# A change to a kernel

A Trainium2 kernel in Tile for eight cores. Each change is traced through the code before it is run; then its result is given, and at the end why.

## The inputs

From the reference program:

~~~python
kernel_name = 'mk_seq_postln_d1_jaxref_r4_b1a3d0'
~~~

The reference program's inputs, by name, type and shape, before any split over the cores:

~~~text
L0_attn_x: bfloat16 [4, 2048, 256]
L0_attn_norm_w: bfloat16 [256]
L0_attn_in_proj_w: bfloat16 [1024, 256]
L0_attn_out_proj_w: bfloat16 [256, 512]
L0_attn_conv_w_f: bfloat16 [512, 1, 4]
L0_attn_conv_b_f: bfloat16 [512]
L0_attn_xproj_w_f: bfloat16 [48, 512]
L0_attn_dtproj_w_f: bfloat16 [512, 16]
L0_attn_dtproj_b_f: bfloat16 [512]
L0_attn_A_log_f: bfloat16 [512, 16]
L0_attn_D_f: bfloat16 [512]
L0_attn_conv_w_b: bfloat16 [512, 1, 4]
L0_attn_conv_b_b: bfloat16 [512]
L0_attn_xproj_w_b: bfloat16 [48, 512]
L0_attn_dtproj_w_b: bfloat16 [512, 16]
L0_attn_dtproj_b_b: bfloat16 [512]
L0_attn_A_log_b: bfloat16 [512, 16]
L0_attn_D_b: bfloat16 [512]
L0_ffn_gate_w: bfloat16 [10, 256]
L0_ffn_gate_b: bfloat16 [10]
L0_ffn_expert_w: bfloat16 [8, 256, 256]
L0_ffn_expert_b: bfloat16 [8, 256]
~~~

## The kernel

This version passes the check below. Lines that stand in the diff are not repeated here, as marked.

~~~python
import concourse.bass as bass
import concourse.tile as tile
from concourse import mybir
F32 = mybir.dt.float32
BF = mybir.dt.bfloat16
HF = mybir.dt.float16
FR = mybir.dt.float32r
ALU = mybir.AluOpType
ACT = mybir.ActivationFunctionType
PSUM = bass.MemoryType.PSUM
DRAM = bass.MemoryType.DRAM
CH = [4, 4, 4, 4]
NC = len(CH)
C0 = [sum(CH[:i]) for i in range(NC)]
TM = max(CH) * 128
KM = max(CH)
NB = 16
G = 4
N = 16
EPS = 1e-5
def input_shard_spec():
    return {"L0_attn_x": (("core_a", "core_b"), None, None)}
def kernel(tc, ins, outs):
    from contextlib import ExitStack
    with ExitStack() as es:
        es.enter_context(tc.manual_schedule())
        _body(tc, ins, outs, es)
def _body(tc, ins, outs, es):
    nc = tc.nc
    V, S, P_, T_, Y = nc.vector, nc.scalar, nc.gpsimd, nc.tensor, nc.sync
    i_ = {k[len("L0_"):]: v for k, v in ins.items()}
    x = i_["attn_x"]
    out = outs[0]
    def pool(name, bufs=1, space=None):
        kw = {} if space is None else {"space": space}
        return es.enter_context(tc.tile_pool(name=name, bufs=bufs, **kw))
# ... lines 37 to 45 stand in the diff
    xb = [wp.tile([128, 256], BF, name=f"xb{j}") for j in range(NB)]
    def load_x(j):
        off = dirv * (128 * (15 - 2 * j)) + 128 * j
# ... lines 49 to 55 stand in the diff
            src = i_["attn_" + nm + f]
            if nm in names:
                nd = len(src.shape)
                if nd == 3:
                    src = src.rearrange("(p g) a k -> p (g a k)", g=4)
                elif nd == 2:
                    src = src.rearrange("(p g) k -> p (g k)", g=4)
                else:
# ... lines 64 to 70 stand in the diff
    Y.dma_start(out=inw[0][:], in_=i_["attn_in_proj_w"][0:512, :].rearrange("(p g) c -> p g c", g=4))
    Y.dma_start(out=nw[:], in_=i_["attn_norm_w"].rearrange("(h p) -> p h", h=2))
    for j in range(CH[0]):
        load_x(j)
# ... lines 75 to 81 stand in the diff
    ew = wp.tile([128, 2, 8, 256], BF, name="ew")
    zt = wp.tile([128, 512], HF, name="zt")
    dbd = dr.tile([KM, 128, 16, 128], HF, name="dbd")
    def late_loads0():
        for q in range(4):
            Y.dma_start(out=dbd[:, :, q * 4:q * 4 + 4, :].rearrange("k p n t -> p k (n t)"), in_=zt[:].unsqueeze(1).to_broadcast([128, KM, 512]))
    def late_loads():
        Y.dma_start(out=opw[:], in_=i_["attn_out_proj_w"].rearrange("(h p) d -> p h d", h=2))
        for j in range(CH[0], NB):
            load_x(j)
        Y.dma_start(out=gw[:], in_=i_["ffn_gate_w"][:, :])
        Y.dma_start(out=gb[:], in_=i_["ffn_gate_b"].rearrange("(a n) -> a n", a=1))
        Y.dma_start(out=eb[:], in_=i_["ffn_expert_b"][:, :])
        for h in range(2):
            Y.dma_start(out=ew[:, h], in_=i_["ffn_expert_w"][:, h * 128:(h + 1) * 128, :].rearrange("e p h -> p e h"))
    S.preload_act_table_set("natural_log_exp_and_others")
    epsT = wp.tile([128, 1], F32, name="epsT")
    V.memset(epsT[:], EPS)
    V.memset(zt[:], 0.0)
    onesw = wp.tile([128, 128], BF, name="onesw")
    V.memset(onesw[:], 1.0)
    I = wp.tile([128, 128], BF, name="I")
    J = wp.tile([128, 128], BF, name="J")
    P_.affine_select(out=I[:], in_=onesw[:], pattern=[[-1, 128]], compare_op=ALU.is_equal, fill=0.0, base=0, channel_multiplier=1)
    P_.affine_select(out=J[:], in_=onesw[:], pattern=[[1, 128]], compare_op=ALU.is_equal, fill=0.0, base=-127, channel_multiplier=1)
    for s, f in enumerate("fb"):
        load_small(P_, s, f, ("conv_b_", "dtproj_b_"))
    for s, f in enumerate("fb"):
        load_small(P_, s, f, ("A_log_", "D_", "dtproj_w_"))
    for q in range(14):
        wm = pm.tile([128, 512], F32, name="m")
        T_.matmul(wm[:], lhsT=zt[:, 0:128], rhs=zt[:], start=True, stop=True)
    tab = wp.tile([128, 8], F32, name="tab")
    V.memset(tab[:], 0.0)
    V.memset(tab[:, 1::2], 1.0)
    dsel = wp.tile([128, 2], F32, name="dsel")
    V.tensor_copy(dsel[:, 1:2], tab[:, bass.ds(pid, 1)])
    V.tensor_scalar(out=dsel[:, 0:1], in0=dsel[:, 1:2], scalar1=-1.0, scalar2=1.0, op0=ALU.mult, op1=ALU.add)
    def select(dst, a, b, tmp):
        n = a.shape[0]
        V.tensor_scalar(out=tmp, in0=a, scalar1=dsel[:n, 0:1], scalar2=None, op0=ALU.mult)
        V.scalar_tensor_tensor(out=dst, in0=b, scalar=dsel[:n, 1:2], in1=tmp, op0=ALU.mult, op1=ALU.add)
    Pm = wp.tile([128, 128], BF, name="Pm")
    tmpP = wp.tile([128, 128], BF, name="tmpP")
    select(Pm[:], I[:], J[:], tmpP[:])
    ws = wp.tile([128, KW], F32, name="ws")
    tmpW = wp.tile([128, KW], F32, name="tmpW")
    select(ws[:, 0:16], wfb[:, 0, 0:16], wfb[:, 1, 0:16], tmpW[:, 0:16])
    cw = ws[:, 0:16]
    cb_ = ws[:, 16:20]
    db_ = ws[:, 20:24]
# ... lines 133 to 139 stand in the diff
                S.activation(dcw[:, g, k, :], I[:], ACT.Copy, scale=cw[:, g * 4 + k:g * 4 + k + 1])
            else:
                V.tensor_scalar(out=dcw[:, g, k, :], in0=I[:], scalar1=cw[:, g * 4 + k:g * 4 + k + 1], scalar2=None, op0=ALU.mult)
    V.tensor_copy(nwf[:], nw[:])
    xps = wp.tile([48, 512], BF, name="xps")
    tmpX = wp.tile([48, 512], BF, name="tmpX")
    A = wp.tile([128, 64], F32, name="A")
    wsb = wp.tile([128, 64], BF, name="wsb")
    xpT = wp.tile([128, 4, 64], BF, name="xpT")
    dtT = wp.tile([16, 4, 128], BF, name="dtT")
    cwt = wp.tile([128, 2, 4, 4, 128], HF, name="cwt")
    IR = wp.tile([128, 128], FR, name="IR")
    JR = wp.tile([128, 128], FR, name="JR")
    P2 = wp.tile([128, 128], BF, name="P2")
    dD = wp.tile([128, 4, 128], BF, name="dD")
    zw = wp.tile([128, 2, 4, 128], HF, name="zw")
    opT = wp.tile([128, 4, 256], FR, name="opT")
    gT = wp.tile([128, 2, 10], BF, name="gT")
    def w_conv():
        for g in range(G):
            for h in range(2):
                ps = pm.tile([128, 4, 128], F32, name="m")
                T_.matmul(ps[:], lhsT=inw[0][:, g, h * 128:(h + 1) * 128], rhs=dcw[:, g], start=True, stop=True)
                if h:
                    S.activation(cwt[:, h, :, g, :], ps[:], ACT.Copy, scale=nwf[:, h:h + 1])
                else:
                    V.tensor_scalar(out=cwt[:, h, :, g, :], in0=ps[:], scalar1=nwf[:, h:h + 1], scalar2=None, op0=ALU.mult)
    def w_x():
        select(xps[:], xpw[:, 0, :], xpw[:, 1, :], tmpX[:])
        select(ws[:, 24:KW], wfb[:, 0, 24:KW], wfb[:, 1, 24:KW], tmpW[:, 24:KW])
        V.tensor_copy(wsb[:], ws[:, 92:156])
        V.memset(xpT[:], 0.0)
        psx = pm.tile([128, 4, 64], F32, name="m")
        xv = xps[:].rearrange("e (p g) -> e g p", g=4)
        for g in range(G):
            T_.matmul(psx[:, g, 0:48], lhsT=xv[:, g, :], rhs=I[0:48, 0:48], start=True, stop=True)
        V.tensor_copy(xpT[:, :, 0:16], psx[:, :, 0:16])
        V.tensor_copy(xpT[:, :, 32:64], psx[:, :, 16:48])
        psd = pm.tile([16, 4, 128], F32, name="m")
        for g in range(G):
# ... lines 180 to 186 stand in the diff
    def late_weights():
        for h in range(2):
            ps = pm.tile([128, 4, 128], F32, name="m")
# ... lines 190 to 196 stand in the diff
            for k in range(2):
# ... lines 198 to 213 stand in the diff
        S.preload_act_table_set("natural_log_exp_and_others")
    def rstd(dst, var, scale, tmp):
        S.activation(tmp, var, ACT.Ln, bias=epsT[:], scale=scale)
        S.activation(dst, tmp, ACT.Exp, scale=-0.5)
    def rms(c):
        nb = CH[c]
        T = nb * 128
        d = st[c]
        ss = tp.tile([128, 8], F32, name="ss")
        sq = tp.tile([128, 256], BF, name="sq")
# ... lines 224 to 251 stand in the diff
        ps = pm.tile([128, 512], F32, name="m")
        q = 0
        for k in range(4):
# ... lines 255 to 287 stand in the diff
        d = st[c]
        xd = d["xd"] = tp.tile([64, TM], HF, name="xd")
# ... lines 290 to 301 stand in the diff
                load_c(c, n)
            d["db"] = [cp.tile([128, KM, 4, 128], HF, name=f"db{q}") for q in range(2)]
            bt = d["bt"] = tp.tile([128, 8, 16], F32, name="bt", bufs=1)
            ps = pm.tile([128, 8, 64], F32, name="m")
            for k in range(nb):
                T_.matmul(ps[:, k, :], lhsT=xd[:, k * 128:(k + 1) * 128], rhs=I[0:64, 0:64], start=True, stop=True)
            V.tensor_copy(bt[:, :nb, :], ps[:, :nb, 32:48])
        if True:
            base = dbd[:]
            for k in range(nb):
                dst = bass.AP(tensor=base.tensor, offset=base.offset + k * 128 * 2048, ap=[[128, 16], [2049, 128]])
                Y.dma_start(out=dst, in_=xd[32:48, k * 128:(k + 1) * 128])
# ... lines 314 to 326 stand in the diff
        Y.dma_start(out=t[:, :nb], in_=dbd[:nb, :, q * 4:q * 4 + 4, :].rearrange("k p n t -> p k n t"))
        st[c]["db"].append(t)
    def bdiag0(c, n):
        d = st[c]
        bt = d["bt"]
        t = d["db"][n // 4]
        nb = CH[c]
        if n >= 8:
            return
        if n % 4 != 3:
            for k in range(nb):
                V.tensor_scalar(out=t[:, k, n % 4, :], in0=I[:], scalar1=bt[:, k, n:n + 1], scalar2=None, op0=ALU.mult)
# ... lines 339 to 352 stand in the diff
        d = st[c]
# ... lines 354 to 383 stand in the diff
            (recv,) = cc.sems
            inc = cc.remote_dma_broadcast_einops(ev[:], src, remote_sem=recv, repeat="R p k f -> S R p k f")
            cc.wait_inc(recv, inc, acquire=[ev[:]])
# ... lines 387 to 406 stand in the diff
        j = C0[c] + k
        q = 0
        if first:
            T_.matmul(ps, lhsT=P2[:], rhs=xb[j][:], start=not pre, stop=False, skip_group_check=True)
            T_.matmul(ps, lhsT=JR[:], rhs=part[j], start=False, stop=False, skip_group_check=True)
        for g in gs:
            T_.matmul(ps, lhsT=d["yg"][g][:, k * 128:(k + 1) * 128], rhs=opT[:, g, :], start=False, stop=(last and g == gs[-1]), skip_group_check=True)
    def ln_apply(src, ps, ks, outs_, nm, tail):
# ... lines 415 to 431 stand in the diff
            else:
                S.activation(outs_[q], ps[q], ACT.Identity, scale=rs[:, q:q + 1], bias=nm_[:, q:q + 1])
    def post(c, tail):
        d = st[c]
# ... lines 436 to 471 stand in the diff
        ex = tp.tile([128, KM, 8], F32, name="ex", bufs=1)
# ... lines 473 to 481 stand in the diff
        V.tensor_scalar(out=den[:, :nb], in0=den[:, :nb], scalar1=1e-37, scalar2=None, op0=ALU.max)
        V.reciprocal(den[:, :nb], den[:, :nb])
# ... lines 484 to 494 stand in the diff
            T_.matmul(po, lhsT=wT[:, k, :], rhs=eb[:], start=True, stop=False, skip_group_check=True)
            for h in range(2):
                T_.matmul(po[:, h * 128:(h + 1) * 128], lhsT=xT[:, k, h, :], rhs=I[:], start=False, stop=False, skip_group_check=True)
            for e in range(8):
                T_.matmul(po, lhsT=I[:], rhs=ts[e][:], start=False, stop=(e == 7), skip_group_check=True)
        prev = None
        for k0 in range(0, nb, 2):
            m = min(2, nb - k0)
# ... lines 503 to 534 stand in the diff
        BK = 128 * 256
        for r in range(8):
            b = r // 2
            if r % 2 == 0:
                o0 = b * L + BK * b0
                src = ev[r]
            else:
                o0 = b * L + BK * (15 - b0 - nblk + 1)
# ... lines 543 to 642 stand in the diff
~~~

## The check

Each version is built for the chip and then run in the instruction-level simulator with its race detector on. The run must end, and the outputs must be finite and agree with the reference within bounds. A version can fail by a data race, a semaphore race, a deadlock, NaN or inf, wrong values, a read of memory that it has not written, or a refusal by the build. The simulator fills memory that was never written with NaN and refuses most reads of bytes that still belong to an earlier tile. Tile gives a tile its slot at its first write; tiles of one tag take their slots in the order in which the code first writes them, while other ready work may be reordered; a deadlock over slots is found when the kernel is built. The race detector takes semaphore waits and drains, with what follows from them, as order. Queue order serves between TensorE's matmuls and transposes, except in the row-tile case below; on another engine it does not order a compute instruction's write after an earlier compute instruction's read, whatever the distance. It also counts as data races, when nothing orders them, two engines on one PSUM bank and 32-partition quadrant, reads included; two matmuls from different row tiles of one tiling mode into one bank and quadrant; and two Pool instructions in which different Q7 cores both read or both write the same 16 partitions, the cores being counted from each operand's start partition. A wait on an engine's compute instruction covers its earlier compute instructions. Most reads of SBUF or PSUM bytes last written under another tensor's name are refused, padding included.

## Change 1, to the kernel above

~~~diff
--- before.py
+++ after.py
@@ -37,9 +37,9 @@
     wp = pool("w")
     cp = pool("c")
     tp = pool("t", 2)
-    pb = pool("pb", 3, PSUM)
+    pb = pool("pb", 2, PSUM)
     py = pool("py", 2, PSUM)
-    pm = pool("pm", 3, PSUM)
+    pm = pool("pm", 2, PSUM)
     dr = pool("dr", 1, DRAM)
     pid = nc.partition_id()
     dirv = pid % 2
@@ -49,7 +49,7 @@
         Y.dma_start(out=xb[j][:], in_=x[0, bass.ds(off, 128), :])
     KW = 16 + 4 + 4 + 64 + 4 + 64
     wfb = wp.tile([128, 2, KW], BF, name="wfb")
-    inw = [tp.tile([128, 4, 256], BF, name=f"inw{q}", tag="a", bufs=8) for q in range(2)]
+    inw = [tp.tile([128, 4, 256], BF, name=f"inw{q}", tag="a", bufs=5) for q in range(2)]
     def load_small(eng, s, f, names):
         o = 0
         for nm, w in (("conv_w_", 16), ("conv_b_", 4), ("dtproj_b_", 4), ("A_log_", 64), ("D_", 4), ("dtproj_w_", 64)):
@@ -64,7 +64,7 @@
                     src = src.rearrange("(p g) -> p g", g=4)
                 eng.dma_start(out=wfb[:, s, o:o + w], in_=src)
             o += w
-    xpw = tp.tile([48, 2, 512], BF, name="xpw", tag="a", bufs=8)
+    xpw = tp.tile([48, 2, 512], BF, name="xpw", tag="a", bufs=5)
     nw = wp.tile([128, 2], BF, name="nw")
     for s, f in enumerate("fb"):
         load_small(Y, s, f, ("conv_w_",))
@@ -75,7 +75,7 @@
     for s, f in enumerate("fb"):
         Y.dma_start(out=xpw[:, s, :], in_=i_["attn_xproj_w_" + f][:, :])
     Y.dma_start(out=inw[1][:], in_=i_["attn_in_proj_w"][512:1024, :].rearrange("(p g) c -> p g c", g=4))
-    opw = tp.tile([128, 2, 512], BF, name="opw", tag="a", bufs=8)
+    opw = tp.tile([128, 2, 512], BF, name="opw", tag="a", bufs=5)
     gw = wp.tile([10, 256], BF, name="gw")
     gb = wp.tile([1, 10], BF, name="gb")
     eb = wp.tile([8, 256], BF, name="eb")
@@ -133,7 +133,7 @@
     Al = ws[:, 24:88]
     Dv = ws[:, 88:92]
     nwf = wp.tile([128, 2], F32, name="nwf")
-    dcw = tp.tile([128, 4, 4, 128], BF, name="dcw", tag="h", bufs=4)
+    dcw = tp.tile([128, 4, 4, 128], BF, name="dcw", tag="h", bufs=3)
     for g in range(G):
         for k in range(4):
             if g == 3:
@@ -180,7 +180,7 @@
             T_.matmul(psd[:, g, :], lhsT=wsb[:, g * 16:(g + 1) * 16], rhs=I[:], start=True, stop=True)
         V.tensor_copy(dtT[:], psd[:])
         S.activation(A[:], Al, ACT.Exp)
-        V.tensor_scalar(out=A[:], in0=A[:], scalar1=-1.0, scalar2=None, op0=ALU.mult)
+        V.tensor_scalar(out=A[:], in0=A[:], scalar1=-1.0, scalar2=-1e-24, op0=ALU.mult, op1=ALU.min)
         for g in range(G):
             V.tensor_scalar(out=dD[:, g, :], in0=I[:], scalar1=Dv[:, g:g + 1], scalar2=None, op0=ALU.mult)
         V.tensor_copy(IR[:], I[:])
@@ -190,7 +190,8 @@
             for g in range(G):
                 T_.matmul(ps[:, g, :], lhsT=inw[1][:, g, h * 128:(h + 1) * 128], rhs=I[:], start=True, stop=True)
             S.activation(zw[:, h], ps[:], ACT.Copy, scale=nwf[:, h:h + 1])
-            yield
+            yield 0.5
+    def late_weights2():
         ov = opw[:].rearrange("p h (q g) -> p h g q", g=4)
         for gg in range(2):
             ps = pm.tile([128, 2, 256], F32, name="m")
@@ -198,16 +199,18 @@
                 for h in range(2):
                     T_.matmul(ps[:, k, h * 128:(h + 1) * 128], lhsT=ov[:, h, gg * 2 + k, :], rhs=I[:], start=True, stop=True)
             S.activation(opT[:, gg * 2:gg * 2 + 2, :], ps[:], ACT.Copy, scale=0.5)
-            yield
+            yield 0.5
         ps = pm.tile([128, 2, 10], F32, name="m")
         for h in range(2):
             T_.matmul(ps[:, h, :], lhsT=gw[:, h * 128:(h + 1) * 128], rhs=I[0:10, 0:10], start=True, stop=True)
         S.activation(gT[:], ps[:], ACT.Copy)
         S.activation(P2[:], Pm[:], ACT.Copy, scale=2.0)
         S.activation(JR[:], J[:], ACT.Copy)
-        yield
+        yield 0.5
     st = [dict() for _ in range(NC)]
     state = wp.tile([128, G, N], F32, name="state")
+    dec2 = [wp.tile([128, G, N], F32, name=f"dec{q}") for q in range(2)]
+    ent = wp.tile([128, G, N], FR, name="ent")
     xtail = wp.tile([128, 2, 3], HF, name="xtail")
     V.memset(xtail[:], 0.0)
     def lnexp():
@@ -224,28 +227,34 @@
         for k in range(nb):
             S.activation(sq[:], xb[C0[c] + k][:], ACT.Square, accum_out=ss[:, k:k + 1])
             if k % 2:
-                yield
+                yield 0.3
         rs = tp.tile([128, 8], F32, name="rs")
         rstd(rs[:, :nb], ss[:, :nb], 1.0 / 256, tp.tile([128, 8], F32, name="rt")[:, :nb])
-        yield
+        xss = []
+        for k in range(nb):
+            xs = tp.tile([128, 256], HF, name="xs", bufs=4)
+            xss.append(xs)
+            if c == 0:
+                V.tensor_scalar(out=xs[:], in0=xb[C0[c] + k][:], scalar1=rs[:, k:k + 1], scalar2=None, op0=ALU.mult)
+            else:
+                S.activation(xs[:], xb[C0[c] + k][:], ACT.Copy, scale=rs[:, k:k + 1])
+        yield 1.2
         xn = d["xn"] = tp.tile([128, 2, 3 + TM], HF, name="xn", bufs=1)
         S.activation(xn[:, :, 0:3], xtail[:], ACT.Copy)
+        pss = []
         for k0 in range(0, nb, 2):
-            m = min(2, nb - k0)
             ps = pm.tile([128, 2, 2, 128], F32, name="m")
-            for k in range(m):
-                xs = tp.tile([128, 256], HF, name="xs", bufs=3)
-                if c == 0:
-                    V.tensor_scalar(out=xs[:], in0=xb[C0[c] + k0 + k][:], scalar1=rs[:, k0 + k:k0 + k + 1], scalar2=None, op0=ALU.mult)
-                else:
-                    S.activation(xs[:], xb[C0[c] + k0 + k][:], ACT.Copy, scale=rs[:, k0 + k:k0 + k + 1])
+            pss.append(ps)
+            for k in range(2):
                 for h in range(2):
-                    T_.matmul(ps[:, h, k, :], lhsT=xs[:, h * 128:(h + 1) * 128], rhs=Pm[:], start=True, stop=True)
-            yield
-            S.activation(xn[:, :, 3 + k0 * 128:3 + (k0 + m) * 128].rearrange("p h (k t) -> p h k t", k=m), ps[:, :, 0:m, :], ACT.Copy)
+                    T_.matmul(ps[:, h, k, :], lhsT=xss[k0 + k][:, h * 128:(h + 1) * 128], rhs=Pm[:], start=True, stop=True)
+            yield 0.3
+        yield 0.7
+        for k0 in range(0, nb, 2):
+            S.activation(xn[:, :, 3 + k0 * 128:3 + (k0 + 2) * 128].rearrange("p h (k t) -> p h k t", k=2), pss[k0 // 2][:], ACT.Copy)
         if c + 1 < NC:
             S.activation(xtail[:], xn[:, :, T:T + 3], ACT.Copy)
-        yield
+        yield 1.0
     def conv_mm(c, g):
         T = CH[c] * 128
         xn = st[c]["xn"]
@@ -255,33 +264,62 @@
             for h in range(2):
                 T_.matmul(ps[:, :T], lhsT=cwt[:, h, k, g, :], rhs=xn[:, h, k:k + T], start=(q == 0), stop=(q == 7))
                 q += 1
+                if q == 4:
+                    yield 0.55
         return ps
-    def conv_act(c, g, ps):
+    def conv0():
+        for g in range(G):
+            m = conv_mm(0, g)
+            ps = None
+            while ps is None:
+                try:
+                    next(m)
+                except StopIteration as e:
+                    ps = e.value
+            xc = tp.tile([128, TM], HF, name="xc", bufs=8)
+            st[0].setdefault("xc", []).append(xc)
+            S.activation(xc[:], ps[:], ACT.Silu, bias=cb_[:, g:g + 1])
+    def z_mm(c, g):
         T = CH[c] * 128
-        xc = tp.tile([128, TM], HF, name="xc", bufs=8)
-        st[c].setdefault("xc", []).append(xc)
-        S.activation(xc[:, :T], ps[:, :T], ACT.Silu, bias=cb_[:, g:g + 1])
-    def conv(c):
-        pss = []
-        for g in range(3):
-            pss.append(conv_mm(c, g))
-            yield
-        for g in range(3):
-            conv_act(c, g, pss[g])
-        conv_act(c, 3, conv_mm(c, 3))
-    def zproj(c):
-        T = CH[c] * 128
-        d = st[c]
-        xn = d["xn"]
-        d["sz"] = []
+        xn = st[c]["xn"]
+        ps = pm.tile([128, 512], F32, name="m")
+        for h in range(2):
+            T_.matmul(ps[:, :T], lhsT=zw[:, h, g, :], rhs=xn[:, h, 3:3 + T], start=(h == 0), stop=(h == 1))
+        sz = tp.tile([128, TM], HF, name="sz", bufs=8)
+        st[c].setdefault("sz", []).append(sz)
+        return sz, ps
+    def conv_z(c):
+        xcs = []
+        if c:
+            prev = None
+            for g in range(G):
+                ps = yield from conv_mm(c, g)
+                if prev is not None:
+                    S.activation(prev[0][:], prev[1][:], ACT.Copy)
+                xc = tp.tile([128, TM], HF, name="xc", bufs=8)
+                xcs.append(xc)
+                prev = (xc, ps)
+                yield 0.55
+            S.activation(prev[0][:], prev[1][:], ACT.Copy)
+        zs = []
         for g in range(G):
-            sz = tp.tile([128, TM], HF, name="sz", bufs=8)
-            d["sz"].append(sz)
-            ps = pm.tile([128, 512], F32, name="m")
-            for h in range(2):
-                T_.matmul(ps[:, :T], lhsT=zw[:, h, g, :], rhs=xn[:, h, 3:3 + T], start=(h == 0), stop=(h == 1))
-            S.activation(sz[:, :T], ps[:, :T], ACT.Silu)
+            sz, ps = z_mm(c, g)
+            yield 0.45
+            if g < 2:
+                S.activation(sz[:], ps[:], ACT.Copy)
+                ps = sz
+            zs.append((sz, ps))
+        yield 0.4
+        for sz, ps in zs[2:]:
+            S.activation(sz[:], ps[:], ACT.Silu)
+        for g, xc in enumerate(xcs):
+            S.activation(xc[:], xc[:], ACT.Silu, bias=cb_[:, g:g + 1])
+        for sz, ps in zs[:2]:
+            S.activation(sz[:], ps[:], ACT.Silu)
+        if c:
+            st[c]["xc"] = xcs
         lnexp()
+        yield (3.2 if c < 2 or C0[c - 2] >= 8 else 1.0)
     def xproj(c):
         nb = CH[c]
         T = nb * 128
@@ -290,12 +328,13 @@
         ps = pm.tile([64, 512], F32, name="m")
         for g in range(G):
             T_.matmul(ps[:, :T], lhsT=xpT[:, g, :], rhs=d["xc"][g][:, :T], start=(g == 0), stop=(g == G - 1))
+        yield 0.8
         S.activation(xd[:, :T], ps[:, :T], ACT.Copy)
-        yield
+        yield 0.8
         cd = dr.tile([16, TM], HF, name=f"cd{c}")
         Y.dma_start(out=cd[:, :T], in_=xd[48:64, :T])
         d["cd"] = cd
-        d["cb"] = []
+        d["cbp"] = []
         d["db"] = []
         if c == 0:
             for n in range(0, N, 2):
@@ -314,13 +353,13 @@
         if c == 0:
             for q in range(2, 4):
                 load_b(c, q)
-        yield
+        yield 0.2
     def load_c(c, n):
         T = CH[c] * 128
         d = st[c]
         cbt = cp.tile([128, 2, TM], HF, name=f"cb{n}")
         Y.dma_start(out=cbt[:, :, :T], in_=d["cd"][n:n + 2, :T].partition_broadcast(128))
-        d["cb"] += [cbt[:, 0, :], cbt[:, 1, :]]
+        d["cbp"].append(cbt)
     def load_b(c, q):
         nb = CH[c]
         t = cp.tile([128, KM, 4, 128], HF, name=f"db{q}")
@@ -339,14 +378,16 @@
         else:
             P_.affine_select(out=t[:, :nb, n % 4, :], in_=bt[:, :nb, n:n + 1].to_broadcast([128, nb, 128]),
                              pattern=[[0, nb], [-1, 128]], compare_op=ALU.is_equal, fill=0.0, base=0, channel_multiplier=1)
-    def dt(c, g):
-        T = CH[c] * 128
-        d = st[c]
+    def a0(c):
+        if c:
+            for g in range(G):
+                S.activation(dec2[c % 2][:, g, :], A[:, g * 16:(g + 1) * 16], ACT.Exp, scale=st[c]["dl"][g][:, 0:1])
+    def dt_mm(c, g):
         dl = tp.tile([128, TM], F32, name="dl", bufs=8)
-        d.setdefault("dl", []).append(dl)
+        st[c].setdefault("dl", []).append(dl)
         ps = pm.tile([128, 512], F32, name="m")
-        T_.matmul(ps[:, :T], lhsT=dtT[:, g, :], rhs=d["xd"][0:16, :T], start=True, stop=True)
-        S.activation(dl[:, :T], ps[:, :T], ACT.Softplus, bias=db_[:, g:g + 1])
+        T_.matmul(ps[:], lhsT=dtT[:, g, :], rhs=st[c]["xd"][0:16, :], start=True, stop=True)
+        return ps
     def ut(c, g):
         nb = CH[c]
         T = nb * 128
@@ -354,30 +395,46 @@
         u = tp.tile([128, TM], BF, name="u")
         eng = V if c == 0 or g == 1 else P_
         eng.tensor_tensor(u[:, :T], d["dl"][g][:, :T], d["xc"][g][:, :T], ALU.mult)
-        yield
+        (V if c == 0 else P_).memset(d["dl"][g][:, 0:1], 1e28)
+        yield 0.5
         ps = pm.tile([128, 8, 128], BF, name="m")
         for k in range(nb):
             T_.transpose(ps[:, k, :], u[:, k * 128:(k + 1) * 128], I[:])
-        yield
+        yield 0.5
         t = tp.tile([128, KM, 128], BF, name="ut", bufs=8)
         d.setdefault("ut", []).append(t)
         S.activation(t[:, :nb, :], ps[:, :nb, :], ACT.Copy)
-        yield
+        yield 0.5
     def prologue(c):
         yield from rms(c)
-        yield from conv(c)
-        zproj(c)
-        yield
+        yield from conv_z(c)
+        if c >= 2 and C0[c - 2] < 8:
+            yield from outproj(c - 2)
         yield from xproj(c)
+        ps = []
         for g in range(G):
-            dt(c, g)
+            p = dt_mm(c, g)
+            yield 0.35
+            if g < 2:
+                S.activation(st[c]["dl"][g][:], p[:], ACT.Copy)
+                p = st[c]["dl"][g]
+            ps.append(p)
+        yield 0.3
+        for g in (2, 3, 0, 1):
+            S.activation(st[c]["dl"][g][:], ps[g][:], ACT.Softplus, bias=db_[:, g:g + 1])
         lnexp()
-        yield
-        for g in range(G):
-            yield from ut(c, g)
+        a0(c)
+        yield 2.3
+        yield from uts(c, [0, 1])
+    def uts(c, gs):
+        gens = [ut(c, g) for g in gs]
+        for _ in range(3):
+            for q in gens:
+                next(q, None)
+                yield 0.3
+            yield 0.5
     groups = [list(range(8))]
     part = [None] * NB
-    snd = [wp.tile([128, CH[c], 256], FR, name=f"snd{c}") for c in range(NC) if C0[c] < 8]
     def gather(src, nblk, name, dt_):
         ev = dr.tile([8, 128, nblk, 256], dt_, name=name)
         with tc.collective(replica_groups=groups, shared_outs=[ev[:]], sems=1) as cc:
@@ -387,20 +444,29 @@
         return ev
     def outproj(c):
         d = st[c]
+        d["ev"] = []
+        for k0 in range(0, CH[c], 2):
+            pss = []
+            for k in (k0, k0 + 1):
+                ps = pm.tile([128, 256], F32, name="m")
+                pss.append(ps)
+                for g in range(G):
+                    T_.matmul(ps[:], lhsT=d["yg"][g][:, k * 128:(k + 1) * 128], rhs=opT[:, g, :], start=(g == 0), stop=(g == G - 1))
+                yield 0.5
+            if k0 == 0:
+                yield 1.2
+            for ps in pss:
+                snd = tp.tile([128, 1, 256], FR, name="snd", bufs=4)
+                S.activation(snd[:, 0, :], ps[:], ACT.Copy)
+                d["ev"].append(gather(snd[:].bitcast(F32), 1, f"ex{c}_{len(d['ev'])}", F32))
+                yield 0.4
+    def receive(c):
+        sp = (pid + 1 - 2 * dirv).with_bounds(min_val=0, max_val=7, guaranteed_mod_val=0, out_of_modulus=1)
         for k in range(CH[c]):
-            ps = pm.tile([128, 256], F32, name="m")
-            for g in range(G):
-                T_.matmul(ps[:], lhsT=d["yg"][g][:, k * 128:(k + 1) * 128], rhs=opT[:, g, :], start=(g == 0), stop=(g == G - 1))
-            S.activation(snd[c][:, k, :], ps[:], ACT.Copy)
-            yield
-        nblk = CH[c]
-        ev = gather(snd[c][:].bitcast(F32), nblk, f"ex{c}", F32)
-        pt = wp.tile([128, nblk, 256], FR, name=f"part{c}")
-        sp = (pid + 1 - 2 * dirv).with_bounds(min_val=0, max_val=7, guaranteed_mod_val=0, out_of_modulus=1)
-        Y.dma_start(out=pt[:].bitcast(F32), in_=ev[bass.ds(sp, 1)].rearrange("a p k f -> (a p) k f"))
-        for k in range(nblk):
-            part[15 - (C0[c] + k)] = pt[:, k, :]
-        yield
+            pt = wp.tile([128, 1, 256], FR, name=f"part{c}_{k}")
+            Y.dma_start(out=pt[:].bitcast(F32), in_=st[c]["ev"][k][bass.ds(sp, 1)].rearrange("a p k f -> (a p) k f"))
+            part[15 - (C0[c] + k)] = pt[:, 0, :]
+        yield 0.2
     ob = {c: wp.tile([128, CH[c], 256], BF, name=f"ob{c}") for c in range(NC) if C0[c] >= 8}
     def op_mm(c, ps, k, gs, first, last, pre=False):
         d = st[c]
@@ -415,17 +481,18 @@
         m = len(ps)
         s6 = tp.tile([128, 4, 6], F32, name="s6")
         mv = tp.tile([128, 4, 2], F32, name="mv")
+        yield 0.8
         for q in range(m):
             V.bn_stats(s6[:, q, :], ps[q])
             V.bn_aggr(mv[:, q, :], s6[:, q, :])
-        yield
+        yield 0.8
         rs = tp.tile([128, 4], F32, name="rs4")
         rt = tp.tile([128, 4], F32, name="rt4")
         rstd(rs[:, :m], mv[:, :m, 1], 1.0, rt[:, :m])
-        yield
+        yield 0.8
         nm_ = tp.tile([128, 4], F32, name="nm4")
         V.scalar_tensor_tensor(out=nm_[:, :m], in0=mv[:, :m, 0], scalar=-1.0, in1=rs[:, :m], op0=ALU.mult, op1=ALU.mult)
-        yield
+        yield 0.8
         for q in range(m):
             if tail and q % 2:
                 V.tensor_scalar(out=outs_[q], in0=ps[q], scalar1=rs[:, q:q + 1], scalar2=nm_[:, q:q + 1], op0=ALU.mult, op1=ALU.add)
@@ -436,36 +503,41 @@
         nb = CH[c]
         x1 = tp.tile([128, KM, 256], HF, name="x1", bufs=1)
         xT = tp.tile([128, KM, 2, 128], HF, name="xT", bufs=1)
-        pss = d.get("pss", [])
+        pss = list(d.get("pss", []))
         for k0 in range(0, nb, 2):
-            m = min(2, nb - k0)
             if tail:
-                ps = pss[k0 // 2]
-                for k in range(m):
-                    op_mm(c, ps[:, k, :], k0 + k, [3], False, True)
+                for k in range(2):
+                    op_mm(c, pss[k0 // 2][:, k, :], k0 + k, [3], False, True)
             else:
                 ps = pm.tile([128, 2, 256], F32, name="m")
-                for k in range(m):
+                pss.append(ps)
+                for k in range(2):
                     op_mm(c, ps[:, k, :], k0 + k, [0, 1, 2, 3], True, True)
-            yield
-            yield from ln_apply(None, [ps[:, k, :] for k in range(m)], None, [x1[:, k0 + k, :] for k in range(m)], "l1", tail)
-            yield
+            yield 0.7
+        yield 0.7
+        yield from ln_apply(None, [pss[k // 2][:, k % 2, :] for k in range(nb)], None, [x1[:, k, :] for k in range(nb)], "l1", tail)
+        yield 0.7
+        for k0 in range(0, nb, 2):
             pt = pm.tile([128, 2, 2, 128], F32, name="m")
-            for k in range(m):
+            for k in range(2):
                 for h in range(2):
                     T_.matmul(pt[:, k, h, :], lhsT=x1[:, k0 + k, h * 128:(h + 1) * 128], rhs=Pm[:], start=True, stop=True)
-            yield
-            S.activation(xT[:, k0:k0 + m], pt[:, :m], ACT.Copy)
-            yield
+            yield 0.7
+            if tail and k0:
+                V.tensor_copy(xT[:, k0:k0 + 2], pt[:])
+            else:
+                S.activation(xT[:, k0:k0 + 2], pt[:], ACT.Copy)
+        yield 0.7
         pl = pm.tile([128, KM, 16], F32, name="m")
         for k in range(nb):
             for h in range(2):
                 T_.matmul(pl[:, k, 0:10], lhsT=xT[:, k, h, :], rhs=gT[:, h, :], start=(h == 0), stop=False)
             T_.matmul(pl[:, k, 0:10], lhsT=onesw[0:1, :], rhs=gb[:], start=False, stop=True)
-        yield
+        yield 0.7
         lg = tp.tile([128, KM, 10], F32, name="lg", bufs=1)
         S.activation(lg[:, :nb], pl[:, :nb, 0:10], ACT.Copy)
-        yield
+        yield 0.7
+        yield 0.7
         m8 = tp.tile([128, KM, 8], F32, name="m8", bufs=1)
         for k in range(nb):
             V.max(m8[:, k, :], lg[:, k, :])
@@ -473,9 +545,10 @@
         V.tensor_tensor(ex[:, :nb], lg[:, :nb, 0:8], m8[:, :nb, 0:1].to_broadcast([128, nb, 8]), ALU.subtract)
         w = tp.tile([128, KM, 8], F32, name="wr", bufs=1)
         V.tensor_tensor(w[:, :nb], lg[:, :nb, 0:8], m8[:, :nb, 1:2].to_broadcast([128, nb, 8]), ALU.is_ge)
-        yield
+        yield 0.7
         S.activation(ex[:, :nb], ex[:, :nb], ACT.Exp)
-        yield
+        yield 0.7
+        yield 0.7
         V.tensor_tensor(w[:, :nb], w[:, :nb], ex[:, :nb], ALU.mult)
         den = tp.tile([128, KM, 1], F32, name="den", bufs=1)
         V.reduce_sum(den[:, :nb], w[:, :nb], axis=mybir.AxisListType.X)
@@ -484,11 +557,11 @@
         V.tensor_tensor(w[:, :nb], w[:, :nb], den[:, :nb].to_broadcast([128, nb, 8]), ALU.mult)
         wb = tp.tile([128, KM, 8], BF, name="wb", bufs=1)
         V.tensor_copy(wb[:, :nb], w[:, :nb])
-        yield
+        yield 0.7
         pw = pm.tile([8, KM, 128], F32, name="m")
         for k in range(nb):
             T_.matmul(pw[:, k, :], lhsT=wb[:, k, :], rhs=I[:], start=True, stop=True)
-        yield
+        yield 0.7
         wT = tp.tile([8, KM, 128], BF, name="wT", bufs=1)
         S.activation(wT[:, :nb], pw[:, :nb], ACT.Copy)
         def accum(po, k, ts):
@@ -503,32 +576,35 @@
             tss = []
             for k in range(k0, k0 + m):
                 ts = []
-                for q in range(4):
-                    pe = (pb if tail else pm).tile([128, 2, 256], F32, name="b" if tail else "m")
-                    for h in range(2):
-                        T_.matmul(pe[:], lhsT=xT[:, k, h, :], rhs=ew[:, h, 2 * q:2 * q + 2, :], start=(h == 0), stop=(h == 1))
-                    for r_ in range(2):
+                for q in range(0, 4, 2 if tail else 1):
+                    w2 = 2 if tail else 1
+                    pe = (pb if tail else pm).tile([128, 2 * w2, 256], F32, name="b" if tail else "m")
+                    for q2 in range(w2):
+                        for h in range(2):
+                            T_.matmul(pe[:, 2 * q2:2 * q2 + 2, :], lhsT=xT[:, k, h, :], rhs=ew[:, h, 2 * (q + q2):2 * (q + q2) + 2, :], start=(h == 0), stop=(h == 1))
+                    for r_ in range(2 * w2):
                         t = tp.tile([128, 256], BF, name="ft", bufs=16)
                         ts.append(t)
                         e = 2 * q + r_
-                        if tail and r_:
+                        if tail and r_ % 2:
                             V.tensor_scalar(out=t[:], in0=pe[:, r_, :], scalar1=w[:, k, e:e + 1], scalar2=None, op0=ALU.mult)
                         else:
                             S.activation(t[:], pe[:, r_, :], ACT.Copy, scale=w[:, k, e:e + 1])
-                    yield
+                    yield 0.55
                 tss.append(ts)
             po = pm.tile([128, 2, 256], F32, name="m")
             for k in range(m):
                 accum(po[:, k, :], k0 + k, tss[k])
-            yield
+            yield 0.7
+            yield 0.7
             yield from ln_apply(None, [po[:, k, :] for k in range(m)], None, [ob[c][:, k0 + k, :] for k in range(m)], "l2", tail)
-            yield
+            yield 0.7
             if tail:
                 yield from store(c, k0, m)
     def store(c, k0, nblk):
         b0 = C0[c] + k0
         ev = gather(ob[c][:, k0:k0 + nblk, :], nblk, f"og{c}_{k0}", BF)
-        yield
+        yield 5
         ev_ = ev[:]
         oa = out[:, :, :]
         L = 2048 * 256
@@ -543,100 +619,161 @@
                 src = bass.AP(tensor=ev_.tensor, offset=ev_.offset + r * BK * nblk + 256 * (nblk - 1), ap=[[256 * nblk, 128], [-256, nblk], [1, 256]])
             r0 = (o0 - b * L) // 256
             Y.dma_start(out=out[b, r0:r0 + 128 * nblk, :].rearrange("(k p) f -> p k f", k=nblk), in_=src)
-        yield
+        yield 0.5
     def background(c):
         if c == 0:
+            yield from uts(0, [1])
+        yield from uts(c, [2, 3])
+        if c == 0:
             yield from late_weights()
-            zproj(0)
-            yield
+            yield from conv_z(0)
         own = c > 0 and C0[c - 1] >= 8
-        if c > 0 and not own:
-            yield from outproj(c - 1)
         if c + 1 < NC:
             yield from prologue(c + 1)
+        if c == 0:
+            yield from late_weights2()
+        elif not own:
+            yield from receive(c - 1)
         if own:
+            while len(st[c - 1]["yg"]) < G:
+                yield 0.5
             yield from post(c - 1, False)
             yield from store(c - 1, 0, CH[c - 1])
         if c == NC - 1:
             d = st[c]
             d["pss"] = []
-            yield
-            while len(d["yg"]) < 3:
-                yield
+            yield 0.5
+            while len(d.get("yg", [])) < 3:
+                yield 0.5
             for k0 in range(0, CH[c], 2):
                 ps = pm.tile([128, 2, 256], F32, name="m")
                 d["pss"].append(ps)
                 T_.matmul(ps[:], lhsT=zt[:, 0:128], rhs=zt[:], start=True, stop=False, skip_group_check=True)
                 for k in range(min(2, CH[c] - k0)):
                     op_mm(c, ps[:, k, :], k0 + k, [0, 1, 2], True, False, True)
-                    yield
-    def main(c):
-        nb = CH[c]
-        T = nb * 128
-        d = st[c]
-        d["yg"] = []
-        bg = background(c)
-        pend = []
-        def acc(it):
-            g, n, hc, yt = it
-            if n == 0:
-                T_.matmul(yt[:, :T], lhsT=dD[:, g, :], rhs=d["xc"][g][:, :T], start=True, stop=False, skip_group_check=True)
-            T_.matmul(yt[:, :T], lhsT=IR[:], rhs=hc[:, :T], start=False, stop=(n == N - 1), skip_group_check=True)
-            if n == N - 1:
-                yg = tp.tile([128, TM], FR, name="yg", bufs=5)
-                d["yg"].append(yg)
-                V.tensor_tensor(yg[:, :T], yt[:, :T], d["sz"][g][:, :T], ALU.mult)
-        for g in range(G):
-            yt = py.tile([128, 512], F32, name="y")
-            for n in range(N):
-                if n % 2 == 0:
-                    h2 = tp.tile([128, 2, TM], F32, name="h", bufs=4)
-                if c == 0 and g == 0:
-                    bdiag0(c, n)
-                a = tp.tile([128, TM], F32, name="a", bufs=8)
-                S.activation(a[:, :T], d["dl"][g][:, :T], ACT.Exp, scale=A[:, g * 16 + n:g * 16 + n + 1])
-                b = pb.tile([128, 512], F32, name="b")
-                for k in range(nb):
-                    T_.matmul(b[:, k * 128:(k + 1) * 128], lhsT=d["ut"][g][:, k, :], rhs=d["db"][n // 4][:, k, n % 4, :], start=True, stop=True)
-                next(bg, None)
-                h = h2[:, n % 2, :]
-                init = 0.0 if c == 0 else state[:, g, n:n + 1]
-                V.tensor_tensor_scan(h[:, :T], a[:, :T], b[:, :T], init, ALU.mult, ALU.add)
-                hc = tp.tile([128, TM], FR, name="hc", bufs=4)
-                P_.tensor_tensor(hc[:, :T], h[:, :T], d["cb"][n][:, :T], ALU.mult)
-                if n % 2 == 1 and c + 1 < NC:
-                    Y.dma_start(out=state[:, g, n - 1:n + 1], in_=h2[:, :, T - 1])
-                if g == G - 1 and c + 1 < NC:
-                    if n % 2 == 1:
-                        load_c(c + 1, n - 1)
-                    if n % 4 == 3:
-                        load_b(c + 1, n // 4)
-                if len(pend) >= 2:
-                    acc(pend.pop(0))
-                pend.append((g, n, hc, yt))
+                    yield 0.5
+    items = [(c, g, n) for c in range(NC) for g in range(G) for n in range(0, N, 2)]
+    LA = 4
+    YD = 3
+    at, bt_, yt_ = {}, {}, {}
+    due = [0]
+    bgs = [None] * NC
+    def drain(c):
+        if c >= 0 and bgs[c] is not None:
+            for _ in bgs[c]:
+                pass
+    loads = []
+    def emit_a(i):
+        c, g, n = items[i]
+        if g == 0 and n == 0 and c > 0:
+            print("left a", c - 1, sum(1 for _ in bgs[c - 1]))
+            for f, q in loads:
+                f(c, q)
+            loads.clear()
+        a = tp.tile([128, 2, TM], F32, name="a", bufs=5)
+        at[i] = a
+        for j in range(2):
+            S.activation(a[:, j, :], st[c]["dl"][g][:], ACT.Exp, scale=A[:, g * 16 + n + j:g * 16 + n + j + 1])
+    def emit_b(i):
+        c, g, n = items[i]
+        d = st[c]
+        if c == 0 and g == 0:
+            bdiag0(c, n)
+            bdiag0(c, n + 1)
+        b = pb.tile([128, 2, 512], F32, name="b")
+        bt_[i] = b
+        for j in range(2):
+            m = n + j
+            for k in range(CH[c]):
+                T_.matmul(b[:, j, k * 128:(k + 1) * 128], lhsT=d["ut"][g][:, k, :], rhs=d["db"][m // 4][:, k, m % 4, :], start=True, stop=(c == 0 or k > 0), skip_group_check=True)
+                if c and k == 0:
+                    T_.matmul(b[:, j, 0:1], lhsT=IR[:], rhs=ent[:, g, m:m + 1], start=False, stop=True, skip_group_check=True)
+    def emit_acc(i, hc):
+        c, g, n = items[i]
+        d = st[c]
+        if n == 0:
+            yt_[c, g] = py.tile([128, 512], F32, name="y")
+            T_.matmul(yt_[c, g][:], lhsT=dD[:, g, :], rhs=d["xc"][g][:], start=True, stop=False, skip_group_check=True)
+        for j in range(2):
+            T_.matmul(yt_[c, g][:], lhsT=IR[:], rhs=hc[:, j, :], start=False, stop=(n + j == N - 1), skip_group_check=True)
+            if j == 0:
+                T_.matmul(yt_[c, g][:], lhsT=zt[:, 0:128], rhs=zt[:], start=False, stop=False, skip_group_check=True)
+    def emit_yg(i):
+        c, g, n = items[i]
+        d = st[c]
+        yg = tp.tile([128, TM], FR, name="yg", bufs=5)
+        d.setdefault("yg", []).append(yg)
+        V.tensor_tensor(yg[:], yt_[c, g][:], d["sz"][g][:], ALU.mult)
+    def run():
+        ia = ib = 0
+        pend, ypend = [], []
+        for i, (c, g, n) in enumerate(items):
+            if g == 0 and n == 0:
+                if c:
+                    print("left", c - 1, sum(1 for _ in bgs[c - 1]))
+                drain(c - 1)
+                bgs[c] = background(c)
+                due[0] = i
+            while ia < len(items) and ia <= i + LA:
+                emit_a(ia)
+                ia += 1
+            while ib < len(items) and ib <= i + 1:
+                emit_b(ib)
+                ib += 1
+            if c and n == 12 and g < G - 1:
+                P_.tensor_tensor(ent[:, g + 1, :], dec2[c % 2][:, g + 1, :], state[:, g + 1, :], ALU.mult)
+            if c + 1 < NC and g == G - 1 and n == 10:
+                drain(c)
+                P_.tensor_tensor(ent[:, 0, :], dec2[(c + 1) % 2][:, 0, :], state[:, 0, :], ALU.mult)
+            while due[0] <= i:
+                v = next(bgs[c], None)
+                if v is None:
+                    break
+                due[0] = max(due[0], i - 1) + v
+            h = tp.tile([128, 2, TM], F32, name="h", bufs=3)
+            V.tensor_tensor_scan(h[:].rearrange("p j t -> p (j t)"), at.pop(i)[:].rearrange("p j t -> p (j t)"), bt_.pop(i)[:].rearrange("p j t -> p (j t)"), 0.0, ALU.mult, ALU.add)
+            hc = tp.tile([128, 2, TM], FR, name="hc", bufs=3)
+            P_.tensor_tensor(hc[:], h[:], st[c]["cbp"][n // 2][:], ALU.mult)
+            if c + 1 < NC:
+                Y.dma_start(out=state[:, g, n:n + 2], in_=h[:, :, TM - 1])
+                if g == G - 1:
+                    loads.append((load_c, n))
+                    if n % 4 == 2:
+                        loads.append((load_b, n // 4))
+                    while loads and "cd" in st[c + 1]:
+                        f, q = loads.pop(0)
+                        f(c + 1, q)
+            pend.append((i, hc))
+            if len(pend) > 2:
+                q, hq = pend.pop(0)
+                emit_acc(q, hq)
+                if items[q][2] == N - 2:
+                    ypend.append((i + YD, q))
+            if ypend and ypend[0][0] <= i:
+                emit_yg(ypend.pop(0)[1])
         while pend:
-            acc(pend.pop(0))
-        left = sum(1 for _ in bg)
-        print("chunk", c, "background left", left)
-    w_conv()
+            q, hq = pend.pop(0)
+            emit_acc(q, hq)
+            if items[q][2] == N - 2:
+                emit_yg(q)
+        print("left", NC - 1, sum(1 for _ in bgs[NC - 1]))
+    late_loads()
+    late_loads0()
     for _ in rms(0):
         pass
+    w_conv()
     select(ws[:, 16:24], wfb[:, 0, 16:24], wfb[:, 1, 16:24], tmpW[:, 16:24])
-    for _ in conv(0):
-        pass
     w_x()
-    late_loads0()
+    conv0()
     for _ in xproj(0):
         pass
     for g in range(G):
-        dt(0, g)
+        p = dt_mm(0, g)
+        S.activation(st[0]["dl"][g][:], p[:], ACT.Softplus, bias=db_[:, g:g + 1])
     lnexp()
-    for g in range(G):
-        for _ in ut(0, g):
-            pass
-    late_loads()
-    for c in range(NC):
-        main(c)
+    for _ in ut(0, 0):
+        pass
+    run()
     c = NC - 1
     for _ in post(c, True):
         pass
~~~

### Trace

1. The hunks, in order.
- PSUM pools: `pb` 3→2, `pm` 3→2, `py` stays 2.
- Tag "a": 8→5 slots. Tag "h": 4→3.
- `A` gains a `min` with -1e-24.
- `late_weights` is split; yields carry numbers.
- New `dec2`, `ent`.
- `rms`: four `xs` live, two PSUM tiles.
- `conv0`, `z_mm`, `conv_z` replace `conv`, `zproj`.
- `xproj`: list `cbp`. `a0` and `dt_mm` replace `dt`. `ut` sets `dl[:, 0:1]` to 1e28.
- `outproj` sends one block per gather from a 4-slot `snd`; `receive` is separate.
- `post`: four blocks in the first layer norm; tail expert tile of two banks.
- `background` is reordered; `run()` works on pairs of n.

2. PSUM space. A `b` tile is [128, 2, 512] fp32, 4096 bytes, two banks; two slots make four banks. `py` takes two and `pm` two. The sum is 8 of 8, so it fits. The tail's `pe` is [128, 4, 256], also two banks, and each matmul covers 512 columns of one bank.

3. Can two `m` slots be exceeded? `rms` holds two. `conv_z` holds the present and the previous tile, and the previous one is copied out before the third opens. The z part copies g 0 and 1 to `sz` and holds 2 and 3 until `Silu`. `dt_mm` follows the same pattern. `uts` holds two. `outproj` holds two, then copies them. `post` holds two `pss`, and `pt` opens after `ln_apply` has read them. The last `pss` pair opens at the end of background(3). No third tile is ever live.

4. The scan over a pair. It runs over 1024 elements with initial 0.0. Does state leak from half 0 into half 1? `ut` sets column 0 of `dl` to 1e28 after u reads it. A is at most -1e-24, so the exponent is at most -1e4 and exp gives 0. Products stay finite in fp32. The first column is then b alone. For c>0 the matmul with `rhs=ent[:, g, m:m+1]` adds decay times state into column 0.

5. Its flags. For k=0, start=True writes columns 0..127 and sets their bits; the `ent` matmul with start=False adds into column 0. For k=1, start=True clears the bank's bits but not its data. The Trainium skill's PSUM page states that `first_mm` clears bits only, so column 0 survives. All these writes are on TensorE over full rows.

6. Is `dl` column 0 altered before `a0` or u need it? `a0(c)` is written before `uts(c, [0, 1])`, and the groups 2 and 3 come later still. Is it altered before `emit_a`? Chunk 0, g=1: the first background step at i=0 does it, and `emit_a(8)` comes at i=4. g=2 starts at due 2.4; `emit_a(16)` comes at i=12. For the next chunk, `emit_a` at idx 4 of g=3 exhausts the old background through the `sum` inside `print`. The mask is always earlier.

7. `ent` and `state`. `ent[g+1]` is written at n=12 (idx 6), after `emit_b` through idx 7; idx 8, the first reader, is emitted at step 7. `ent[0]` is written at n=10 of g=3. The state read for g+1 precedes that chunk's state DMA for g+1. Chunk 0 has written all of state. `dec2` alternates by parity. Reads and writes use tile names, so Tile orders the engines.

8. Loads for the next chunk. `load_c` for n=0..6 runs at idx 4 or before, over `cb` tiles whose Pool reads are already emitted. n=8..14 follow their own reads. `load_b` is queued at n=2, 6, 10, 14, after `emit_b` for both its pairs. `"cd"`, `cbp` and the `dbd` DMAs are emitted without a yield between them, so no load sees half of it.

9. Tag "a". `inw[0]`, `xpw`, `inw[1]` and `opw` take four of five slots. `inw[0]` and `xpw` are done before `run()`. At i=0 five `a` tiles are asked for and three slots are available. Does `a3` on ScalarE wait for ever? It waits for scan(0), which needs a0 and b(0); b(0) needs `bdiag0` on VectorE or Pool and a `ut` already made. Nothing there sits behind `a3` on ScalarE. While `inw[1]` and `opw` both hold their slots, a(i+4) waits for scan(i+1). A cycle would need a VectorE background instruction that depends on a ScalarE background instruction of its own step or of the step before. In background(0) VectorE does u for chunk 0, whose inputs predate `run()`, and u(1,1), which the `sum` inside `print` emits together with its `Softplus`, after scan(27) and before a(32). After `late_weights` frees `inw[1]` the bound eases to scan(i). The slots come from a free pool, so no particular weight is awaited.

10. Tag "h". `dcw` ends with `w_conv`; three slots then serve `h`. `hc` with three slots is released by acc two steps later on TensorE. That chain advances.

11. `yg` with 5 slots. yg(0,0..3) are held until `outproj(0)`. yg(1,0) is emitted at step 44 and yg(1,1) at step 52. Background(1) starts at 32: uts 3.3, rms 4.1, conv 4.4, z 1.8, then 0.4 and 1.0 give 47.0. The last `outproj` matmuls have due 50.5, so they come at step 51, one step before they are needed. The same holds in chunk 2. In chunk 3 `post(2)` starts about step 101, and yg(3,1) comes at 116. The margin is thin but positive.

12. Python loops. `while len(st[c - 1]["yg"]) < G` occurs only for c=3, whose generator is exhausted after all yg exist. `sz` of chunk 0 is appended near step 7–9, and yg(0,0) reads it at step 12. For z of chunk 2, the old `sz` is last read at step 36.

13. `snd` is reused by chunk 1 after chunk 0's sends. The tile is the collective's operand, so its release covers that reader; most of gather's inner lines are printed and unchanged. `receive(0)` follows `outproj(0)`, and part[8..11] comes from chunk 1 before `post(2)`.

14. Operands. Pool touches only SBUF (`ent`, `dl`, `hc`). The one-column float32r matmul is unusual; the Trainium skill does not say that it is refused. Space: a +4096, h -4096, hc +4096, snd -4096, small tiles about +1280; small growth.

15. Weighing. The riskiest accesses are the `a` slots at the start, closed by scan(0) needing nothing queued behind `a3`, and yg(1,1), closed by step 51 before 52. The one-column matmul remains a small build risk. The forecast is a pass.

Verdict before the run: it passes the check (chance of passing: 66 in 100).

### Result

The version was refused by the build.

~~~text
ValueError: Not enough space for pool "t" with 121.78125 kb per partition, max_allocated=0 in MemoryType.SB. There was 121.3125 kb per partition left
Pool allocated at kernel.py:46
~~~

## Trying a fix

Pool "t" needs 121.78125 kb per partition and 121.3125 kb is left: 0.46875 kb, 480 bytes, too many. From the printed lines, change 1 adds 4096 for tag "a" (eight slots of 2048 become five of 4096) and 4096 for `hc`; "h" and `snd` each give 4096 back. What remains is the fourth `xs`, 512, in pool "t", and `dec2` and `ent`, 512 and 256, in pool "w": 1280 bytes, which likely met about 800 spare. A repair has to free 480 bytes without taking slots from the pipeline. `tmpX` holds 1024 bytes of "w" for the whole kernel, yet only the first `select` in `w_x` uses it. Tag "h" has two slots idle beside `dcw` until `run()`, so `tmpX` can live there.

~~~diff
--- before.py
+++ after.py
@@ -143,5 +143,5 @@
     V.tensor_copy(nwf[:], nw[:])
     xps = wp.tile([48, 512], BF, name="xps")
-    tmpX = wp.tile([48, 512], BF, name="tmpX")
+    tmpX = tp.tile([48, 512], BF, name="tmpX", tag="h", bufs=3)
     A = wp.tile([128, 64], F32, name="A")
     wsb = wp.tile([128, 64], BF, name="wsb")
~~~

Pool "w" shrinks by 1024 bytes and the 4096-byte slots of "h" do not grow, so 122.3125 kb should stand against 121.78125. `dcw` and `tmpX` take two of three slots, and both have their last reader before `run()`, so the scans wait on nothing new. What may still show is a fault the refusal hid: slots of "a", `yg` or "m", the one-column float32r matmul, or a race. These weigh more than the patch. Chance of passing: 72 in 100.

The patched version was refused by the build.

~~~text
(Matmult: I-1429)Source Kernel "test_kernel:timed_kernel"File "kernel.py",line 690 [INTERNAL_ERROR] [NCC_IXCG864] ISA check failed - Please open a support ticket at https:/issues/new. You may also be able to obtain more information using the 'XLA_IR_DEBUG' and 'XLA_HLO_DEBUG' environment variables.
~~~

### A second try, on top of the first

The first fault is gone: the message no longer names pool "t", and the build now stops at a matmul. It says that instruction I-1429, from line 690, fails the ISA check NCC_IXCG864; it names no rule. Counted from the last hunk's start at 619, line 690 is the `ent` matmul in `emit_b`, which change 1 added. Its operands `IR` and `ent` are float32r and it moves one column of `ent` into `b[:, j, 0:1]`. The other printed float32r matmuls move 256 or 512 columns, so the odd single column is the likely cause. The repair must keep one column, since column 1 must stay untouched, and carry the state precisely. Plain float32 does both. A two-column float32r form would need a zeroed partner for every n.

~~~diff
--- before.py
+++ after.py
@@ -211,5 +211,5 @@
     state = wp.tile([128, G, N], F32, name="state")
     dec2 = [wp.tile([128, G, N], F32, name=f"dec{q}") for q in range(2)]
-    ent = wp.tile([128, G, N], FR, name="ent")
+    ent = wp.tile([128, G, N], F32, name="ent")
     xtail = wp.tile([128, 2, 3], HF, name="xtail")
     V.memset(xtail[:], 0.0)
@@ -688,5 +688,5 @@
                 T_.matmul(b[:, j, k * 128:(k + 1) * 128], lhsT=d["ut"][g][:, k, :], rhs=d["db"][m // 4][:, k, m % 4, :], start=True, stop=(c == 0 or k > 0), skip_group_check=True)
                 if c and k == 0:
-                    T_.matmul(b[:, j, 0:1], lhsT=IR[:], rhs=ent[:, g, m:m + 1], start=False, stop=True, skip_group_check=True)
+                    T_.matmul(b[:, j, 0:1], lhsT=IR[:].bitcast(F32), rhs=ent[:, g, m:m + 1], start=False, stop=True, skip_group_check=True)
     def emit_acc(i, hc):
         c, g, n = items[i]
~~~

`IR` holds only zeros and ones, so its float32 view is exact, and `bitcast(F32)` already serves `snd`. The output address, the flags and every dependency stay the same, and `ent` keeps its 256 bytes. The remaining risk is that the ISA check objects to something other than the dtype and the odd count, or that a fault in the slots, a race or a value appears once the build gets through. The line match makes the cause likely. Chance of passing: 70 in 100.

The patched version passed the check.

The pass confirms that the space fits and that the `ent` matmul is accepted with float32 operands; the patched version was not run on a chip. It cures both refusals. The odd column count is not proven as the cause, since no run varied it. "The repair must keep one column" is false: a two-column form with a zeroed partner adds nothing to column 1.

## Why change 1 failed

SBUF pools share each partition, and a pool that exceeds what those opened before it leave is refused; this is the first message's rule. By the printed tiles the tags of "t" add to 124704 bytes. The change enlarges "t" by 8704, `snd` now standing there, and shrinks "w" by 7424. The 800 bytes spare had protected the earlier kernel.

The second refusal was an ISA check, made on each instruction with its operands. It refused the `ent` matmul as float32r and accepted it as float32. The earlier kernel had no such matmul, as its scan took the state as `init`. The runs do not show that every one-column float32r matmul is refused.

On a chip. The build refuses this version, so no program exists and nothing reaches a chip.

The trace in hindsight. Step 14 went wrong. It listed the terms, which sum to +1280, and closed with "small growth". What went unchecked was the room left: the sum was never set against a limit.

The total could be formed. "w" adds to about 55840 bytes, and "c" to 32768 (four `db` and eight `cb` tags). With 124704 for "t" the sum is 213312. The Trainium skill's SBUF page leaves about 208 KiB, or 212992 bytes, after the descriptor scratch. The total is over that by 320; the message's own figure for what is left is 160 bytes tighter still. Step 2 did such a sum for PSUM, and it holds, but no step did it for SBUF.

Steps 14 and 15 did name the one-column float32r matmul as a build risk, and called it small. The first try's run refused that instruction, and the patched version passes with it in float32. Reading the printed lines could point to it as the unusual form, but could not settle the build's answer.

To carry over. When a change alters the slot counts and tile sizes of several tags, add every SBUF pool in bytes against about 208 KiB per partition. A small net growth says nothing until the room left is known. A refusal over space can also hide a refusal of a single instruction, so weigh an operand form that is new to the kernel separately.
